# Instruction order in the softmax-attention head loop: placement of the denominator reciprocal on VectorE and of the value and row-max matmuls on TensorE

A Trainium2 kernel in raw Bass, reviewed for correctness before it was run.

## The reference

~~~python
import numpy as np
import jax
import jax.numpy as jnp
def _softmax(x, axis=-1):
    return jax.nn.softmax(x, axis=axis)
def _gelu(x):
    return jax.nn.gelu(x, approximate=True)
def _silu(x):
    return jax.nn.silu(x)
def _sigmoid(x):
    return jax.nn.sigmoid(x)
def _layernorm(x, axis=-1, eps=1e-05):
    m = jnp.mean(x, axis=axis, keepdims=True)
    v = jnp.var(x, axis=axis, keepdims=True)
    return (x - m) / jnp.sqrt(v + eps)
def _scatter_add(tgt, idx, src, axis=0):
    return tgt.at[idx].add(src)
def _segment_sum(src, seg, n):
    return jax.ops.segment_sum(src, seg, n)
kernel_name = 'mk_adaln_d1_jaxref_r8_47ba79'
def setup_inputs(seed: int=0):
    np.random.seed(seed)
    _w = jnp.asarray
    def _L0_attn_setup():
        import jax, jax.numpy as jnp
        import numpy as np
        import math
        B, L, D = (2, 256, 128)
        H, KV, HD = (16, 4, 64)
        GROUPS = H // KV
        ROPE_BASE = 10000.0
        def _alibi_slopes(n_heads):
            def pow2(n):
                start = 2.0 ** (-2.0 ** (-(math.log2(n) - 3)))
                return [start * start ** i for i in range(n)]
            if math.log2(n_heads).is_integer():
                return pow2(n_heads)
            c = 2 ** math.floor(math.log2(n_heads))
            return pow2(c) + _alibi_slopes(2 * c)[0::2][:n_heads - c]
        def _rope_cos_sin(seq_len, dim, dtype):
            inv_freq = 1.0 / ROPE_BASE ** (jnp.arange(0, dim, 2, dtype=jnp.float32) / dim)
            t = jnp.arange(seq_len, dtype=jnp.float32)
            freqs = t[:, None] * inv_freq[None, :]
            emb = jnp.concatenate([freqs, freqs], axis=-1)
            return (jnp.cos(emb).astype(dtype), jnp.sin(emb).astype(dtype))
        def _rotate_half(x):
            x1, x2 = (x[..., :x.shape[-1] // 2], x[..., x.shape[-1] // 2:])
            return jnp.concatenate([-x2, x1], axis=-1)
        key = jax.random.key(seed)
        ks = jax.random.split(key, 5)
        s = 0.02
        return {'x': jax.random.normal(ks[0], (B, L, D), jnp.float32), 'Wq': jax.random.normal(ks[1], (D, H * HD), jnp.float32) * s, 'Wk': jax.random.normal(ks[2], (D, KV * HD), jnp.float32) * s, 'Wv': jax.random.normal(ks[3], (D, KV * HD), jnp.float32) * s, 'Wo': jax.random.normal(ks[4], (H * HD, D), jnp.float32) * s}
    _L0_attn_in = _L0_attn_setup()
    def _L0_ffn_setup():
        import jax, jax.numpy as jnp
        import numpy as np
        DIM = 128
        DEPTH = 2
        HEADS = 8
        DIM_HEAD = 64
        WINDOW = 64
        INNER = HEADS * DIM_HEAD
        HID = int(DIM * 4 * 2 / 3)
        B, N = (2, 1024)
        QK_SCALE = 8.0
        def shift_token(t):
            t1, t2 = jnp.split(t, 2, axis=-1)
            t2 = jnp.pad(t2, ((0, 0), (1, 0), (0, 0)))[:, :-1]
            return jnp.concatenate([t1, t2], axis=-1)
        def l2norm(t):
            return t / jnp.clip(jnp.linalg.norm(t, axis=-1, keepdims=True), 1e-12)
        def rotate_half(x):
            x1, x2 = jnp.split(x, 2, axis=-1)
            return jnp.concatenate([-x2, x1], axis=-1)
        def rotary_xpos(q, k):
            n = q.shape[-2]
            half_idx = jnp.arange(0, DIM_HEAD, 2, dtype=jnp.float32)
            inv_freq = 1.0 / 10000.0 ** (half_idx / DIM_HEAD)
            t = jnp.arange(n, dtype=jnp.float32)
            freqs = t[:, None] * inv_freq[None, :]
            freqs = jnp.concatenate([freqs, freqs], axis=-1)
            base = (half_idx + 0.4 * DIM_HEAD) / (1.4 * DIM_HEAD)
            power = (t - n // 2) / float(WINDOW // 2)
            scale = base[None, :] ** power[:, None]
            scale = jnp.concatenate([scale, scale], axis=-1)
            cos, sin = (jnp.cos(freqs), jnp.sin(freqs))
            q = q * cos * scale + rotate_half(q) * sin * scale
            k = k * cos / scale + rotate_half(k) * sin / scale
            return (q, k)
        def local_attention(q, k, v):
            b, h, n, d = q.shape
            w = n // WINDOW
            bq = q.reshape(b, h, w, WINDOW, d) * QK_SCALE
            bk = k.reshape(b, h, w, WINDOW, d)
            bv = v.reshape(b, h, w, WINDOW, d)
            def look_around(t):
                p = jnp.pad(t, ((0, 0), (0, 0), (1, 0), (0, 0), (0, 0)))
                return jnp.concatenate([p[:, :, :w], p[:, :, 1:]], axis=3)
            bk, bv = (look_around(bk), look_around(bv))
            bt = jnp.arange(n).reshape(w, WINDOW)
            btp = jnp.pad(bt, ((1, 0), (0, 0)), constant_values=-1)
            btk = jnp.concatenate([btp[:w], btp[1:]], axis=1)
            sim = jnp.einsum('bhwid,bhwjd->bhwij', bq, bk)
            i = bt[:, :, None]
            j = btk[:, None, :]
            mask = (i < j) | (i > j + WINDOW) | (j == -1)
            sim = jnp.where(mask, -jnp.finfo(sim.dtype).max, sim)
            attn = jax.nn.softmax(sim, axis=-1)
            out = jnp.einsum('bhwij,bhwjd->bhwid', attn, bv)
            return out.reshape(b, h, n, d)
        def _layer(x, wqkv, qs, ksc, wo, lg, lb, w1, b1, w2, b2):
            b, n, _ = x.shape
            h = shift_token(x)
            qkv = h @ wqkv
            q, k, v = jnp.split(qkv, 3, axis=-1)
            to_heads = lambda t: t.reshape(b, n, HEADS, DIM_HEAD).transpose(0, 2, 1, 3)
            q, k, v = (to_heads(q), to_heads(k), to_heads(v))
            q = l2norm(q) * qs
            k = l2norm(k) * ksc
            q, k = rotary_xpos(q, k)
            o = local_attention(q, k, v)
            o = o.transpose(0, 2, 1, 3).reshape(b, n, INNER)
            x = x + o @ wo
            h = shift_token(x)
            mu = h.mean(-1, keepdims=True)
            var = h.var(-1, keepdims=True)
            h = (h - mu) / jnp.sqrt(var + 1e-05) * lg + lb
            h = h @ w1 + b1
            a, g = jnp.split(h, 2, axis=-1)
            h = a * jax.nn.gelu(g, approximate=False)
            x = x + h @ w2 + b2
            return x
        key = jax.random.key(seed)
        ks = jax.random.split(key, 6)
        return {'x': jax.random.normal(ks[0], (B, N, DIM), jnp.float32), 'wqkv': jax.random.normal(ks[1], (DEPTH, DIM, 3 * INNER), jnp.float32) * 0.02, 'q_scale': jnp.ones((DEPTH, DIM_HEAD), jnp.float32), 'k_scale': jnp.ones((DEPTH, DIM_HEAD), jnp.float32), 'wo': jax.random.normal(ks[2], (DEPTH, INNER, DIM), jnp.float32) * 0.02, 'ln_g': jnp.ones((DEPTH, DIM), jnp.float32), 'ln_b': jnp.zeros((DEPTH, DIM), jnp.float32), 'w1': jax.random.normal(ks[3], (DEPTH, DIM, 2 * HID), jnp.float32) * 0.02, 'b1': jnp.zeros((DEPTH, 2 * HID), jnp.float32), 'w2': jax.random.normal(ks[4], (DEPTH, HID, DIM), jnp.float32) * 0.02, 'b2': jnp.zeros((DEPTH, DIM), jnp.float32)}
    _L0_ffn_in = _L0_ffn_setup()
    _L0_c = _w((lambda *s: np.random.randn(*s).astype(np.float32) * 0.05)(2, 128))
    _L0_wmod = _w((lambda *s: np.random.randn(*s).astype(np.float32) * 0.05)(128, 6 * 128) * 128 ** (-0.5))
    _d = {'L0_attn_x': _L0_attn_in['x'], 'L0_attn_Wq': _L0_attn_in['Wq'], 'L0_attn_Wk': _L0_attn_in['Wk'], 'L0_attn_Wv': _L0_attn_in['Wv'], 'L0_attn_Wo': _L0_attn_in['Wo'], 'L0_ffn_wqkv': _L0_ffn_in['wqkv'], 'L0_ffn_q_scale': _L0_ffn_in['q_scale'], 'L0_ffn_k_scale': _L0_ffn_in['k_scale'], 'L0_ffn_wo': _L0_ffn_in['wo'], 'L0_ffn_ln_g': _L0_ffn_in['ln_g'], 'L0_ffn_ln_b': _L0_ffn_in['ln_b'], 'L0_ffn_w1': _L0_ffn_in['w1'], 'L0_ffn_b1': _L0_ffn_in['b1'], 'L0_ffn_w2': _L0_ffn_in['w2'], 'L0_ffn_b2': _L0_ffn_in['b2'], 'L0_c': _L0_c, 'L0_wmod': _L0_wmod}
    _x0 = _d['L0_attn_x']
    _d['L0_attn_x'] = jax.random.normal(jax.random.fold_in(jax.random.key(seed), 1), (2, 1024, 128), dtype=_x0.dtype)
    del _x0
    return _d
def reference(L0_attn_x, L0_attn_Wq, L0_attn_Wk, L0_attn_Wv, L0_attn_Wo, L0_ffn_wqkv, L0_ffn_q_scale, L0_ffn_k_scale, L0_ffn_wo, L0_ffn_ln_g, L0_ffn_ln_b, L0_ffn_w1, L0_ffn_b1, L0_ffn_w2, L0_ffn_b2, L0_c, L0_wmod):
    def _L0_attn_ref(x, Wq, Wk, Wv, Wo):
        import jax, jax.numpy as jnp
        import numpy as np
        import math
        B, L, D = (2, 256, 128)
        H, KV, HD = (16, 4, 64)
        GROUPS = H // KV
        ROPE_BASE = 10000.0
        def _alibi_slopes(n_heads):
            def pow2(n):
                start = 2.0 ** (-2.0 ** (-(math.log2(n) - 3)))
                return [start * start ** i for i in range(n)]
            if math.log2(n_heads).is_integer():
                return pow2(n_heads)
            c = 2 ** math.floor(math.log2(n_heads))
            return pow2(c) + _alibi_slopes(2 * c)[0::2][:n_heads - c]
        def _rope_cos_sin(seq_len, dim, dtype):
            inv_freq = 1.0 / ROPE_BASE ** (jnp.arange(0, dim, 2, dtype=jnp.float32) / dim)
            t = jnp.arange(seq_len, dtype=jnp.float32)
            freqs = t[:, None] * inv_freq[None, :]
            emb = jnp.concatenate([freqs, freqs], axis=-1)
            return (jnp.cos(emb).astype(dtype), jnp.sin(emb).astype(dtype))
        def _rotate_half(x):
            x1, x2 = (x[..., :x.shape[-1] // 2], x[..., x.shape[-1] // 2:])
            return jnp.concatenate([-x2, x1], axis=-1)
        b, l, _ = x.shape
        q = (x @ Wq).reshape(b, l, H, HD).transpose(0, 2, 1, 3)
        k = (x @ Wk).reshape(b, l, KV, HD).transpose(0, 2, 1, 3)
        v = (x @ Wv).reshape(b, l, KV, HD).transpose(0, 2, 1, 3)
        k = jnp.repeat(k, GROUPS, axis=1)
        v = jnp.repeat(v, GROUPS, axis=1)
        cos, sin = _rope_cos_sin(l, HD, x.dtype)
        q = q * cos + _rotate_half(q) * sin
        k = k * cos + _rotate_half(k) * sin
        attn = jnp.einsum('bhqd,bhkd->bhqk', q, k) / math.sqrt(HD)
        pos = jnp.arange(l)
        rel = (pos[None, :] - pos[:, None]).astype(x.dtype)
        slopes = jnp.asarray(_alibi_slopes(H), dtype=x.dtype)
        attn = attn + slopes[None, :, None, None] * rel[None, None, :, :]
        attn = jax.nn.softmax(attn, axis=-1)
        out = jnp.einsum('bhqk,bhkd->bhqd', attn, v)
        out = out.transpose(0, 2, 1, 3).reshape(b, l, H * HD)
        return out @ Wo
    def _L0_ffn_ref(x, wqkv, q_scale, k_scale, wo, ln_g, ln_b, w1, b1, w2, b2):
        import jax, jax.numpy as jnp
        import numpy as np
        DIM = 128
        DEPTH = 2
        HEADS = 8
        DIM_HEAD = 64
        WINDOW = 64
        INNER = HEADS * DIM_HEAD
        HID = int(DIM * 4 * 2 / 3)
        B, N = (2, 1024)
        QK_SCALE = 8.0
        def shift_token(t):
            t1, t2 = jnp.split(t, 2, axis=-1)
            t2 = jnp.pad(t2, ((0, 0), (1, 0), (0, 0)))[:, :-1]
            return jnp.concatenate([t1, t2], axis=-1)
        def l2norm(t):
            return t / jnp.clip(jnp.linalg.norm(t, axis=-1, keepdims=True), 1e-12)
        def rotate_half(x):
            x1, x2 = jnp.split(x, 2, axis=-1)
            return jnp.concatenate([-x2, x1], axis=-1)
        def rotary_xpos(q, k):
            n = q.shape[-2]
            half_idx = jnp.arange(0, DIM_HEAD, 2, dtype=jnp.float32)
            inv_freq = 1.0 / 10000.0 ** (half_idx / DIM_HEAD)
            t = jnp.arange(n, dtype=jnp.float32)
            freqs = t[:, None] * inv_freq[None, :]
            freqs = jnp.concatenate([freqs, freqs], axis=-1)
            base = (half_idx + 0.4 * DIM_HEAD) / (1.4 * DIM_HEAD)
            power = (t - n // 2) / float(WINDOW // 2)
            scale = base[None, :] ** power[:, None]
            scale = jnp.concatenate([scale, scale], axis=-1)
            cos, sin = (jnp.cos(freqs), jnp.sin(freqs))
            q = q * cos * scale + rotate_half(q) * sin * scale
            k = k * cos / scale + rotate_half(k) * sin / scale
            return (q, k)
        def local_attention(q, k, v):
            b, h, n, d = q.shape
            w = n // WINDOW
            bq = q.reshape(b, h, w, WINDOW, d) * QK_SCALE
            bk = k.reshape(b, h, w, WINDOW, d)
            bv = v.reshape(b, h, w, WINDOW, d)
            def look_around(t):
                p = jnp.pad(t, ((0, 0), (0, 0), (1, 0), (0, 0), (0, 0)))
                return jnp.concatenate([p[:, :, :w], p[:, :, 1:]], axis=3)
            bk, bv = (look_around(bk), look_around(bv))
            bt = jnp.arange(n).reshape(w, WINDOW)
            btp = jnp.pad(bt, ((1, 0), (0, 0)), constant_values=-1)
            btk = jnp.concatenate([btp[:w], btp[1:]], axis=1)
            sim = jnp.einsum('bhwid,bhwjd->bhwij', bq, bk)
            i = bt[:, :, None]
            j = btk[:, None, :]
            mask = (i < j) | (i > j + WINDOW) | (j == -1)
            sim = jnp.where(mask, -jnp.finfo(sim.dtype).max, sim)
            attn = jax.nn.softmax(sim, axis=-1)
            out = jnp.einsum('bhwij,bhwjd->bhwid', attn, bv)
            return out.reshape(b, h, n, d)
        def _layer(x, wqkv, qs, ksc, wo, lg, lb, w1, b1, w2, b2):
            b, n, _ = x.shape
            h = shift_token(x)
            qkv = h @ wqkv
            q, k, v = jnp.split(qkv, 3, axis=-1)
            to_heads = lambda t: t.reshape(b, n, HEADS, DIM_HEAD).transpose(0, 2, 1, 3)
            q, k, v = (to_heads(q), to_heads(k), to_heads(v))
            q = l2norm(q) * qs
            k = l2norm(k) * ksc
            q, k = rotary_xpos(q, k)
            o = local_attention(q, k, v)
            o = o.transpose(0, 2, 1, 3).reshape(b, n, INNER)
            x = x + o @ wo
            h = shift_token(x)
            mu = h.mean(-1, keepdims=True)
            var = h.var(-1, keepdims=True)
            h = (h - mu) / jnp.sqrt(var + 1e-05) * lg + lb
            h = h @ w1 + b1
            a, g = jnp.split(h, 2, axis=-1)
            h = a * jax.nn.gelu(g, approximate=False)
            x = x + h @ w2 + b2
            return x
        for l in range(DEPTH):
            x = _layer(x, wqkv[l], q_scale[l], k_scale[l], wo[l], ln_g[l], ln_b[l], w1[l], b1[l], w2[l], b2[l])
        return x
    x = L0_attn_x
    mod = (_silu(L0_c) @ L0_wmod).reshape(L0_c.shape[0], 6, 1, -1)
    sa, ca, ga, sb, cb, gb = (mod[:, 0], mod[:, 1], mod[:, 2], mod[:, 3], mod[:, 4], mod[:, 5])
    ga = (2 * (ga >= 0) - 1) * jnp.maximum(jnp.abs(ga), 0.25)
    gb = (2 * (gb >= 0) - 1) * jnp.maximum(jnp.abs(gb), 0.25)
    h = _layernorm(x, axis=-1) * (1 + ca) + sa
    x = x + ga * _L0_attn_ref(h, L0_attn_Wq, L0_attn_Wk, L0_attn_Wv, L0_attn_Wo)
    h = _layernorm(x, axis=-1) * (1 + cb) + sb
    x = x + gb * _L0_ffn_ref(h, L0_ffn_wqkv, L0_ffn_q_scale, L0_ffn_k_scale, L0_ffn_wo, L0_ffn_ln_g, L0_ffn_ln_b, L0_ffn_w1, L0_ffn_b1, L0_ffn_w2, L0_ffn_b2)
    return x
_drawn_inputs = setup_inputs
def setup_inputs(seed=0):
    import zlib
    import numpy as np
    out = dict(_drawn_inputs(seed))
    spreads = {'L0_ffn_q_scale': (1.0, 0.6),
     'L0_ffn_k_scale': (1.0, 0.6),
     'L0_ffn_ln_g': (1.0, 0.6),
     'L0_ffn_ln_b': (0.0, 0.8),
     'L0_ffn_b1': (0.0, 0.8),
     'L0_ffn_b2': (0.0, 0.8)}
    factors = {'L0_attn_Wq': 8.0,
     'L0_attn_Wk': 8.0,
     'L0_attn_Wv': 5.036,
     'L0_attn_Wo': 6.061,
     'L0_ffn_wqkv': 8.0,
     'L0_ffn_wo': 8.0,
     'L0_ffn_w1': 8.0,
     'L0_ffn_w2': 8.0}
    for name, (base, spread) in spreads.items():
        noise = np.random.default_rng([zlib.crc32(name.encode()), seed]).standard_normal(out[name].shape)
        drawn = base * np.exp(spread * noise) if base else spread * noise
        out[name] = jnp.asarray(drawn.astype(out[name].dtype))
    for name, factor in factors.items():
        out[name] = (out[name] * factor).astype(out[name].dtype)
    return out
~~~

## The kernel before

This version deadlocked:

~~~text
DeadlockException: Deadlock detected!
simulate(): machine quiescent with 5 timeline(s) still parked — deadlock:
  core 0 I-1691: parked on SemWait { wait: SyncWait { sync_type: semaphore, id: 155, ant_name: Some("inv_done"), wait_mode: sem_ge_imm, wait_value: Some(1), wait_reg: None }, receive_overhead_ns: 0 }
  core 0 I-2069: parked on SemWait { wait: SyncWait { sync_type: semaphore, id: 148, ant_name: Some("exp_done"), wait_mode: sem_ge_imm, wait_value: Some(13), wait_reg: None }, receive_overhead_ns: 8 }
  core 0 I-2522: parked on SemWait { wait: SyncWait { sync_type: semaphore, id: 147, ant_name: Some("qk_done"), wait_mode: sem_ge_imm, wait_value: Some(13), wait_reg: None }, receive_overhead_ns: 4 }
  core 0 I-3738: parked on SemWait { wait: SyncWait { sync_type: semaphore, id: 143, ant_name: Some("max_mm"), wait_mode: sem_ge_imm, wait_value: Some(28), wait_reg: None }, receive_overhead_ns: 11 }
  core 0 I-5123: parked on SemWait { wait: SyncWait { sync_type: semaphore, id: 155, ant_name: Some("inv_done"), wait_mode: sem_ge_imm, wait_value: Some(1), wait_reg: None }, receive_overhead_ns: 12 }
  Core 0: DVE waits for PE, PE waits for DVE.
  Core 0: DVE is stuck at I-3738 (EventSemaphore, just before kernel.py:518): max_mm (Sem143) is 27 and must be >= 28. PE I-5125 (Matmult, kernel.py:578) would add 1, but comes 2 instructions after I-5123, where PE is stuck; 228 more instructions would add to it.
[cut]
~~~

Parts that the change does not touch are left out, as marked.

~~~python
import math
from contextlib import ExitStack
import concourse.bass as bass
import numpy as np
from concourse import mybir
F32 = mybir.dt.float32
F32R = mybir.dt.float32r
ALU = mybir.AluOpType
ACT = mybir.ActivationFunctionType
AX_X = mybir.AxisListType.X
P = 128
B, N, D = 2, 1024, 128
TB = N // P
T = B * TB
H, KV, HD = 16, 4, 64
PAIRS = H // 2
GROUP = H // KV
HEADS = B * H
QW, KW = H * HD, KV * HD
DEPTH, FH, WIN = 2, 8, 64
INNER = FH * HD
HID = int(D * 4 * 2 / 3)
HC = -(-HID // P)
HLAST = HID - (HC - 1) * P
EPS = 1e-5
BIG = 3e38
POOL_SUMS = (0, 1, 2, 4, 6)
DVE_SUMS = (3, 5, 7)
def shape_constants():
# ... lines 30 to 56 left out
    return {
# ... lines 58 to 61 left out
        "slope": np.tile(slopes.astype(f)[None, :], (P, B)),
        "keybias": np.tile(bias.astype(f), (1, B, 1)),
# ... lines 64 to 74 left out
def adaln_block(nc, x, wq, wk, wv, wo, f_wqkv, f_qs, f_ks, f_wo, f_lg, f_lb, f_w1, f_b1, f_w2, f_b2,
                c, wmod, ident_d, rope_d, xpos_d, far_d, slope_d, keybias_d, mask_d, notfirst_d, out):
    qa_d = nc.dram_tensor("qa_scratch", (B, H, P, TB, P), F32, kind="Internal").ap()
    ka_d = nc.dram_tensor("ka_scratch", (B, KV, P, TB, P), F32, kind="Internal").ap()
    kb_d = nc.dram_tensor("kb_scratch", (B, KV, P, TB, P), F32, kind="Internal").ap()
    v_d = nc.dram_tensor("v_scratch", (B, KV, P, TB, HD), F32, kind="Internal").ap()
    inv_d = nc.dram_tensor("inverse_scratch", (2, N), F32, kind="Internal").ap()
    with ExitStack() as whole:
        whole.enter_context(nc.allow_non_contiguous_dma(reason="a few columns of biases"))
        def sb_in(ctx):
            return lambda name, shape, dt=F32: ctx.enter_context(nc.sbuf_tensor(name, shape, dt))
        def sem(name):
            early_sems.append(nc.alloc_semaphore(name))
# ... lines 88 to 90 left out
        psum = whole.enter_context(nc.psum_tensor("psum", [P, 8, 512], F32))
        def banks(a, n=1):
            return psum[:, a:a + n, :].rearrange("p b c -> p (b c)")
        X = sb("X", [P, T, D])
        XF = sb("XF", [P, T, D])
# ... lines 96 to 109 left out
        with ExitStack() as ph:
# ... lines 111 to 164 left out
            NTR = (H + 2 * KV) // 4
            with nc.Block() as block:
# ... lines 167 to 221 left out
                def _(act):
                    act.wait_ge(ld_c, 16)
                    act.activation(ec[:, :], cT[:, :], ACT.Exp, scale=-1.0).then_inc(ec_done, 1)
                    def modulate(t, s):
                        need(act, xT_done, t + 1)
                        if isinstance(t, int) and t == 0:
                            act.wait_ge(mod_step, 9)
                        need(act, qkv_done, t - 1)
# ... lines 230 to 342 left out
                        need(pe, v_copied, t)
                        for n in range(2):
                            pe.matmul(banks(n), hT[:, s, :], w_sb[:, n * 512:(n + 1) * 512], start=True, stop=True)
                        pe.matmul(banks(2)[:, 0:KW], hT[:, s, :], w_sb[:, QW:QW + KW], start=True, stop=True)
                        pe.matmul(ps_v, hT[:, s, :], w_sb[:, QW + KW:], start=True, stop=True).then_inc(qkv_done, 1)
                    def split_transposed(t, s):
                        need(pe, low_done, 2 * t + 2)
                        for g in range(NTR):
                            need(pe, tr_copied, NTR * t + g - 2)
                            for j in range(4):
                                h = 4 * g + j
                                src = qs_[:, s, h, :] if h < H else ks_[:, s, (h - H) // KV, (h - H) % KV, :]
                                last = pe.transpose(banks(4 + g % 3)[:, j * P:(j + 1) * P], src.bitcast(F32),
                                                    ident[:, :])
                            last.then_inc(tr_done, 1)
                    over_tiles([(x_transposed, 0), (project, 0), (split_transposed, 1)])
        mid = ExitStack()
        OT = sb_in(mid)("OT", [P, B, PAIRS, TB, P])
        DQ = N // 4
        with ExitStack() as ph:
            sb = sb_in(ph)
            QA = sb("QA", [P, 4, N], F32R)
            QB = sb("QB", [P, 2, N], F32R)
            KA = sb("KA", [P, 2, N], F32R)
            KB = sb("KB", [P, 2, N], F32R)
            V = sb("V", [P, 2, TB, HD])
            far = sb("far_sb", [P, N])
            slope = sb("slope_sb", [P, HEADS])
            keybias = sb("keybias_sb", [P, HEADS, TB])
            alibi = sb("alibi", [P, 2, N])
            junk = sb("junk", [P, N], mybir.dt.bfloat16)
            M = sb("M", [P, 2, TB])
            mrow = sb("mrow", [TB, 2, P], F32R)
            E = sb("E", [P, 4, N])
            sum_p = sb("sum_p", [P, 2, N])
            sum_d = sb("sum_d", [P, 2, N])
            den_inv = XF[:, 0:DQ // P, :].rearrange("p t d -> p (t d)")
            inv_wide = XF[:, 4:8, :].rearrange("p t d -> p (t d)")
            ones = sb("ones_m", [P, 32])
            ld_const = sem("ld_const")
            ld_qa = [sem(f"ld_qa{s}") for s in range(4)]
            ld_qb = [sem(f"ld_qb{s}") for s in range(2)]
            ld_m = [sem(f"ld_m{s}") for s in range(2)]
            ld_kv = [sem(f"ld_kv{s}") for s in range(2)]
            qb_zeroed = sem("qb_zeroed")
            alibi_done = sem("alibi_done")
            max_mm = sem("max_mm")
            max_done = sem("max_done")
            m_turned = sem("m_turned")
            mrow_done = sem("mrow_done")
            qk_done = sem("qk_done")
            exp_done = sem("exp_done")
            pv_done = sem("pv_done")
            sum_p_done = sem("sum_p_done")
            sum_d_done = sem("sum_d_done")
            den_mm = sem("den_mm")
            inv_out = sem("inv_out")
            inv_in = sem("inv_in")
            inv_done = sem("inv_done")
            o_done = sem("o_done")
            NP, ND = len(POOL_SUMS) - 1, len(DVE_SUMS) - 1
            def scores(s):
                return banks(2 * s, 2)
            ps_max = banks(4, 2)
            with nc.Block() as block:
                @block.sync
                def _(sp):
                    sp.dma_start(far[:, :], far_d[0].partition_broadcast(P)).then_inc(ld_const, 16)
                    sp.dma_start(slope[:, :], slope_d).then_inc(ld_const, 16)
                    sp.dma_start(keybias[:, :, :], keybias_d).then_inc(ld_const, 16)
                    def load_qa(i, s):
                        sp.dma_start(QA[:, s, :].bitcast(F32).rearrange("p (t c) -> p t c", c=P), qa_d[i // H, i % H])\
                            .then_inc(ld_qa[s], 16)
                    def load_qb(i, s):
                        sp.dma_start(QB[0:HD, s, :].bitcast(F32).rearrange("p (t c) -> p t c", c=P), qa_d[i // H, i % H, 0:HD])\
                            .then_inc(ld_qb[s], 16)
                    def load_m(i, s):
                        need(sp, mrow_done, i + 1)
                        sp.dma_start(QB[HD:HD + 1, s, :].bitcast(F32).rearrange("p (t c) -> p t c", c=P),
                                     mrow[:, s, :].bitcast(F32)).then_inc(ld_m[s], 16)
                    def load_kv(g, s):
                        sp.dma_start(KA[:, s, :].bitcast(F32).rearrange("p (t c) -> p t c", c=P), ka_d[g // KV, g % KV])\
                            .then_inc(ld_kv[s], 16)
                        sp.dma_start(KB[:, s, :].bitcast(F32).rearrange("p (t c) -> p t c", c=P), kb_d[g // KV, g % KV])\
                            .then_inc(ld_kv[s], 16)
                        sp.dma_start(V[:, s, :, :], v_d[g // KV, g % KV]).then_inc(ld_kv[s], 16)
                    def spread_inverse(i, s):
                        need(sp, inv_done, i + 1)
                        sp.dma_start(inv_d[s].rearrange("(c n) -> c n", n=DQ), den_inv[0:P:32, :]).then_inc(inv_out, 16)
                        need(sp, inv_out, 16 * (i + 1))
                        need(sp, o_done, 2 * i)
                        for ch in range(2):
                            sp.dma_start(inv_wide[HD * ch:HD * ch + HD, :],
                                         inv_d[s, ch * 512:(ch + 1) * 512].partition_broadcast(HD)).then_inc(inv_in, 16)
                    load_kv(0, 0)
                    for i in range(3):
                        load_qa(i, i)
                    sp.wait_ge(qb_zeroed, 4)
                    load_qb(0, 0)
                    load_m(0, 0)
                    def head(i, u):
                        fixed = isinstance(i, int)
                        need(sp, qk_done, TB * i)
                        if u % GROUP == 0 and not (fixed and i // GROUP + 1 >= HEADS // GROUP):
                            need(sp, pv_done, TB * i)
                            load_kv(i // GROUP + 1, (u // GROUP + 1) % 2)
                        if not (fixed and i + 3 >= HEADS):
                            load_qa(i + 3, (u + 3) % 4)
                        if not (fixed and i + 1 >= HEADS):
                            load_qb(i + 1, (u + 1) % 2)
                            load_m(i + 1, (u + 1) % 2)
                        if i > 0:
                            spread_inverse(i - 1, (i - 1) % 2)
                    for i in range(HEADS):
                        head(i, i % 8)
                    spread_inverse(HEADS - 1, (HEADS - 1) % 2)
                @block.gpsimd
                def _(pool):
                    def head(i, u):
                        s = u % 2
                        need(pool, den_mm, i - 1)
                        for n, k in enumerate(POOL_SUMS[1:]):
                            need(pool, exp_done, TB * i + k + 1)
                            need(pool, sum_p_done, NP * i + n)
                            first = E[:, POOL_SUMS[0], :] if n == 0 else sum_p[:, s, :]
                            pool.tensor_tensor(sum_p[:, s, :], first, E[:, k % 4, :], ALU.add)\
                                .then_inc(sum_p_done, 1)
                    for i in range(HEADS):
                        head(i, i % 8)
                @block.scalar
                def _(act):
                    act.wait_ge(ld_const, 48)
                    def alibi_row(i, s):
                        need(act, max_done, TB * (i - 1))
                        act.activation(alibi[:, s, :], far[:, :], ACT.Identity,
                                       scale=slope[:, bass.ds(i, 1)])\
                            .then_inc(alibi_done, 1)
                    def take_m(i, s):
                        need(act, m_turned, i + 1)
                        need(act, ld_m[s], 16 * (i // 2))
                        act.activation(mrow[:, s, :], banks(5)[0:TB, 0:P], ACT.Copy).then_inc(mrow_done, 1)
                    def head(i, u):
                        fixed = isinstance(i, int)
                        if not (fixed and i + 2 >= HEADS):
                            alibi_row(i + 2, u % 2)
                        for k in range(TB):
                            if k == 3 and not (fixed and i + 1 >= HEADS):
                                take_m(i + 1, (u + 1) % 2)
                            need(act, qk_done, TB * i + k + 1)
                            need(act, pv_done, TB * i + k - 3)
                            j, old = (i, k - 4) if k >= 4 else (i - 1, k + 4)
                            if old in POOL_SUMS:
                                need(act, sum_p_done, NP * j + max(1, POOL_SUMS.index(old)))
                            else:
                                need(act, sum_d_done, ND * j + max(1, DVE_SUMS.index(old)))
                            kb = keybias[:, i, k:k + 1]
                            act.activation(E[:, k % 4, :], scores(k % 2), ACT.Exp, bias=kb).then_inc(exp_done, 1)
                    alibi_row(0, 0)
                    alibi_row(1, 1)
                    take_m(0, 0)
                    for i in range(HEADS):
                        head(i, i % 8)
                @block.vector
                def _(dve):
                    dve.memset(ones[:, :], 1.0).then_inc(qb_zeroed, 1)
                    dve.memset(junk[:, :], 0.0).then_inc(qb_zeroed, 1)
                    dve.wait_ge(qb_zeroed, 2)
                    for s in range(2):
                        dve.tensor_copy(QB[HD:P, s, :], junk[HD:P, :]).then_inc(qb_zeroed, 1)
                    def max_step(i, s, k):
                        need(dve, max_mm, TB * i + k + 1)
                        if k == 0:
                            need(dve, alibi_done, i + 1)
                            need(dve, m_turned, i - 1)
                        need(dve, max_done, TB * i + k)
                        dve.tensor_tensor_reduce(junk[:, :], ps_max, alibi[:, s, :], -1.0, BIG, ALU.add, ALU.min,
                                                 M[:, s, k:k + 1]).then_inc(max_done, 1)
                    def sum_step(i, s, n):
                        k = DVE_SUMS[n + 1]
                        need(dve, exp_done, TB * i + k + 1)
                        need(dve, sum_d_done, ND * i + n)
                        if n == 0:
                            need(dve, den_mm, i - 1)
                        first = E[:, DVE_SUMS[0] % 4, :] if n == 0 else sum_d[:, s, :]
                        dve.tensor_tensor(sum_d[:, s, :], first, E[:, k % 4, :], ALU.add).then_inc(sum_d_done, 1)
                    def invert(i):
                        need(dve, den_mm, i + 1)
                        need(dve, inv_out, 16 * i)
                        dve.reciprocal(den_inv[:, :], banks(4)[:, 0:DQ]).then_inc(inv_done, 1)
                    def divide(i, u):
                        need(dve, inv_in, 32 * (i + 1))
                        need(dve, pv_done, TB * (i + 1))
                        for ch in range(2):
                            a, r = HD * ch, HD * (u % 2)
                            dst = OT[r:r + HD, i // H, (i % H) // 2, 4 * ch:4 * ch + 4, :].rearrange("p t c -> p (t c)")
                            dve.tensor_tensor(dst, banks(6 + u % 2)[a:a + HD, :], inv_wide[a:a + HD, :], ALU.mult)\
                                .then_inc(o_done, 1)
                    def head(i, u):
                        fixed = isinstance(i, int)
                        for k in range(TB):
                            if not (fixed and i + 2 >= HEADS):
                                max_step(i + 2, u % 2, k)
                            if k == 0 and not (fixed and i == 0):
                                sum_step(i - 1, (u - 1) % 2, 1)
                            if k == 3 and not (fixed and i == 0):
                                invert(i - 1)
                            if k == 7 and not (fixed and i == 0):
                                divide(i - 1, (u - 1) % 8)
                            if k == 6:
                                sum_step(i, u % 2, 0)
                    for i in range(2):
                        for k in range(TB):
                            max_step(i, i, k)
                    for i in range(HEADS):
                        head(i, i % 8)
                    sum_step(HEADS - 1, (HEADS - 1) % 2, 1)
                    invert(HEADS - 1)
                    divide(HEADS - 1, (HEADS - 1) % 8)
                @block.tensor
                def _(pe):
                    pe.wait_ge(qb_zeroed, 4)
                    def max_step(i, u, k):
                        s, g = u % 4, (u // GROUP) % 2
                        if k == 0:
                            need(pe, ld_qa[s], 16 * (i // 4 + 1))
                            if u % GROUP == 0:
                                need(pe, ld_kv[g], 48 * (i // 8 + 1))
                            need(pe, mrow_done, 1 if not isinstance(i, int) or i >= 2 else 0)
                        need(pe, max_done, TB * i + k)
                        if k == 3:
                            if not isinstance(i, int) or i >= 3:
                                need(pe, inv_done, i - 2)
                            if not isinstance(i, int) or i >= 2:
                                need(pe, mrow_done, i)
                        for ch in range(2):
                            last = pe.matmul(banks(4 + ch), QA[:, s, k * P:(k + 1) * P],
                                             KA[:, g, ch * 512:(ch + 1) * 512], start=True, stop=True)
                        last.then_inc(max_mm, 1)
                    def turn_m(i, s):
                        need(pe, max_done, TB * (i + 1))
                        pe.transpose(banks(5)[0:TB, 0:P], M[:, s, :], ident[:, :]).then_inc(m_turned, 1)
                    def qk_step(i, u, k):
                        g = (u // GROUP) % 2
                        if k == 0:
                            need(pe, ld_qb[u % 2], 16 * (i // 2 + 1))
                            need(pe, ld_m[u % 2], 16 * (i // 2 + 1))
                        need(pe, exp_done, TB * i + k - 1)
                        for ch in range(2):
                            pe.matmul(scores(k % 2)[:, ch * 512:(ch + 1) * 512], KA[:, g, k * P:(k + 1) * P],
                                      QA[:, u % 4, ch * 512:(ch + 1) * 512], start=True, stop=False)
                        for ch in range(2):
                            last = pe.matmul(scores(k % 2)[:, ch * 512:(ch + 1) * 512], KB[:, g, k * P:(k + 1) * P],
                                             QB[:, u % 2, ch * 512:(ch + 1) * 512], start=False, stop=True)
                        last.then_inc(qk_done, 1)
                    def pv_step(i, u, k):
                        g = (u // GROUP) % 2
                        need(pe, exp_done, TB * i + k + 1)
                        if k == 0:
                            need(pe, o_done, 2 * (i - 1))
                        for ch in range(2):
                            last = pe.matmul(banks(6 + u % 2)[HD * ch:HD * ch + HD, :], V[:, g, k, :],
                                             E[:, k % 4, ch * 512:(ch + 1) * 512], start=(k == 0), stop=(k == TB - 1))
                        last.then_inc(pv_done, 1)
                    def denominators(i, s):
                        need(pe, sum_p_done, NP * (i + 1))
                        need(pe, sum_d_done, ND * (i + 1))
                        for n, part in enumerate((sum_p, sum_d)):
                            for c in range(4):
                                last = pe.matmul(banks(4)[32 * c:32 * c + 32, 0:DQ], ones[:, :],
                                                 part[:, s, c * DQ:(c + 1) * DQ], start=(n == 0), stop=(n == 1))
                        last.then_inc(den_mm, 1)
                    def head(i, u):
                        fixed = isinstance(i, int)
                        for k in range(TB):
                            qk_step(i, u, k)
                            if k == 3:
                                if fixed and i + 2 >= HEADS:
                                    need(pe, mrow_done, i + 1)
                                    need(pe, inv_done, i - 1)
                                need(pe, max_done, min(TB * (i + 2) + 3, TB * HEADS) if fixed else TB * (i + 2) + 3)
                                if not (fixed and i == 0):
                                    denominators(i - 1, (u - 1) % 2)
                                if not (fixed and i + 1 >= HEADS):
                                    turn_m(i + 1, (u + 1) % 2)
                            if not (fixed and i + 2 >= HEADS):
                                max_step(i + 2, (u + 2) % 8, k)
                            if k > 0:
                                pv_step(i, u, k - 1)
                            elif not (fixed and i == 0):
                                pv_step(i - 1, (u - 1) % 8, TB - 1)
                    for i in range(2):
                        for k in range(TB):
                            max_step(i, i, k)
                    need(pe, max_done, 2 * TB)
                    turn_m(0, 0)
                    for i in range(HEADS):
                        head(i, i % 8)
                    pv_step(HEADS - 1, (HEADS - 1) % 8, TB - 1)
                    pe.wait_ge(inv_done, HEADS - 1)
                    denominators(HEADS - 1, (HEADS - 1) % 2)
        with ExitStack() as ph:
            sb = sb_in(ph)
            ot = sb("ot", [P, 2, PAIRS, P])
            y = sb("y", [P, 2, D])
            bn = sb("bn_o", [P, 2, 6])
            mv = sb("mv_o", [P, 2, 2])
            rstd = sb("rstd_o", [P, 2, 1])
            var_eps = sb("var_eps_o", [P, 2, 1])
            xn = sb("xn_o", [P, 2, D])
            def osem(name):
                return ph.enter_context(nc.semaphore(name))
            staged = osem("staged")
            proj_done = osem("proj_done")
            res_step = osem("res_step")
            rstd_done = osem("rstd_done_o")
            eps_done = osem("eps_done_o")
            mod_step = osem("mod_step_o")
            early_sems.remove(loaded_late)
            nc.clear_and_free_semaphores(early_sems)
            with nc.Block() as block:
                @block.gpsimd
                def _(pool):
                    def ln_rstd(t, s):
                        need(pool, res_step, 4 * t + 4)
                        need(pool, mod_step, 3 * (t - 1))
                        pool.tensor_scalar(var_eps[:, s, :], mv[:, s, 1:2], EPS, None, ALU.add).then_inc(eps_done, 1)
                        need(pool, eps_done, t + 1)
                        pool.tensor_tensor(rstd[:, s, :], var_eps[:, s, :], minus_half[:, 0:1], ALU.pow).then_inc(rstd_done, 1)
                    over_tiles([(ln_rstd, 0)])
                @block.scalar
                def _(act):
                    def stage(t, s):
                        need(act, proj_done, t - 1)
                        act.activation(ot[:, s, :, :], OT[:, t // TB, :, t % TB, :], ACT.Copy).then_inc(staged, 1)
                    over_tiles([(stage, 0)])
                @block.tensor
                def _(pe):
                    pe.wait_ge(loaded_late, 16 * len(late_loads))
                    def project(t, s):
                        need(pe, staged, t + 1)
                        need(pe, res_step, 4 * (t - 2) + 1)
                        for j in range(PAIRS):
                            last = pe.matmul(banks(s)[:, 0:D], ot[:, s, j, :], wo_sb[:, j, :],
                                             start=(j == 0), stop=(j == PAIRS - 1))
                        last.then_inc(proj_done, 1)
                    over_tiles([(project, 0)])
                @block.vector
                def _(dve):
                    def residual(t, s):
                        need(dve, proj_done, t + 1)
                        dve.tensor_tensor(y[:, s, :], banks(s)[:, 0:D], rows[:, t // TB, ga, :], ALU.mult)\
                            .then_inc(res_step, 1)
                        dve.wait_ge(res_step, 4 * t + 1)
                        dve.tensor_tensor(X[:, t, :], X[:, t, :], y[:, s, :], ALU.add).then_inc(res_step, 1)
                        dve.wait_ge(res_step, 4 * t + 2)
                        dve.bn_stats(bn[:, s, :], X[:, t, :]).then_inc(res_step, 1)
                        dve.wait_ge(res_step, 4 * t + 3)
                        dve.bn_aggr(mv[:, s, :], bn[:, s, :]).then_inc(res_step, 1)
                    def modulate(t, s):
                        need(dve, rstd_done, t + 1)
                        dve.tensor_scalar(xn[:, s, :], X[:, t, :], mv[:, s, 0:1], rstd[:, s, :],
                                          ALU.subtract, ALU.mult).then_inc(mod_step, 1)
                        dve.wait_ge(mod_step, 3 * t + 1)
                        dve.tensor_tensor(xn[:, s, :], xn[:, s, :], rows[:, t // TB, cbr, :], ALU.mult)\
                            .then_inc(mod_step, 1)
                        dve.wait_ge(mod_step, 3 * t + 2)
                        dve.tensor_tensor(XF[:, t, :], xn[:, s, :], rows[:, t // TB, sbr, :], ALU.add)\
                            .then_inc(mod_step, 1)
                    over_tiles([(residual, 0), (modulate, 1)])
        mid.close()
        fsb = sb_in(whole)
        XA = fsb("XA", [P, T, D])
        XS = fsb("XS", [P, T, D // 2])
        for l in range(DEPTH):
            local_attention_phase(nc, l, psum, X, XF, XA, XS, ident, minus_half, fw_qkv, fw_o, f_qs, f_ks, xpos_d,
                                  mask_d)
            mlp_phase(nc, l, psum, X, XF, XA, XS, ident, minus_half, fw_1, fw_2, fb_1, f_ln, rows, out)
def local_attention_phase(nc, l, psum, X, XF, XA, XS, ident, minus_half, fw_qkv, fw_o, f_qs, f_ks, xpos_d,
                          mask_d):
    def banks(a, n=1):
        return psum[:, a:a + n, :].rearrange("p b c -> p (b c)")
    with ExitStack() as ph:
        def sb(name, shape, dt=F32):
            return ph.enter_context(nc.sbuf_tensor(f"{name}_a{l}", shape, dt))
        def sem(name):
            return ph.enter_context(nc.semaphore(f"{name}_a{l}"))
        NH = 2 * FH
        HR = 8
        xpos = sb("xpos", [P, TB, 2, 2, HD])
        scale_row = sb("scale_row", [P, 2, HD])
        mask = sb("mask", [P, 2, 2 * WIN])
        hT = sb("hT", [P, HR, P + 1])
        raw = sb("raw", [P, 2, NH, HD])
        sq = sb("sq", [P, NH, HD])
        ss = sb("ss", [P, 2, NH])
        ss_up = sb("ss_up", [P, 2, NH])
        rinv = sb("rinv", [P, 2, NH])
        t1 = sb("t1", [P, NH, HD])
        t2 = sb("t2", [P, 2, NH, HD])
        qk = sb("qk", [P, 2, NH, HD])
        v = sb("v", [P, 2, INNER])
        vp = sb("vp", [P, 2, INNER])
        qT = sb("qT", [P, 2, FH // 2, P])
        kT = sb("kT", [P, 2, FH // 2, WIN + P])
        S = sb("S", [P, 2, FH, 2 * WIN])
        nmax = sb("nmax", [P, 2, FH])
        E = sb("E", [P, 2, FH, 2 * WIN])
        den = sb("den", [P, 2, FH])
        den_inv = sb("den_inv", [P, 2, FH])
        EN = sb("EN", [P, 2, FH, 2 * WIN])
        ET = sb("ET", [P, 2, FH, P])
        oT = sb("oT", [P, 2, FH // 2, P])
        ld = sem("ld")
        cleared = sem("cleared")
        tab_done = sem("tab_done")
        x_turned = sem("x_turned")
        hT_done = sem("hT_done")
        qk_proj = sem("qk_proj")
        raw_done = sem("raw_done")
        sq_done = sem("sq_done")
        ss_done = sem("ss_done")
        up_done = sem("up_done")
        rinv_done = sem("rinv_done")
        sin_done = sem("sin_done")
        cos_done = sem("cos_done")
        sum_done = sem("sum_done")
        qk_done = sem("qk_done")
        qk_turned = sem("qk_turned")
        qkT_done = sem("qkT_done")
        scores_done = sem("scores_done")
        max_done = sem("max_done")
        exp_done = sem("exp_done")
        inv_done = sem("inv_done")
        norm_done = sem("norm_done")
        e_turned = sem("e_turned")
        eT_done = sem("eT_done")
        v_proj = sem("v_proj")
        v_done = sem("v_done")
        vp_in = [sem("vp_in0"), sem("vp_in1")]
        pv_done = sem("pv_done")
        oT_done = sem("oT_done")
        out_proj = sem("out_proj")
        xa_done = sem("xa_done")
        ps_qk = banks(0, 2).rearrange("p (h d) -> p h d", d=HD)
        ps_x = banks(7)[:, 0:P]
        PROJECT, NORMS, FINISH, SCORES, SOFTMAX, TURN_E, PV, OUT = 1, 2, 3, 4, 5, 6, 7, 8
        with nc.Block() as block:
            @block.sync
            def _(sp):
                xs = xpos_d.rearrange("(t p) s (q d) -> p t s q d", p=P, d=HD)
                for t in range(TB):
                    sp.dma_start(xpos[:, t], xs[:, t]).then_inc(ld, 16)
                sp.dma_start(scale_row[:, 0, :], f_qs[l].partition_broadcast(P)).then_inc(ld, 16)
                sp.dma_start(scale_row[:, 1, :], f_ks[l].partition_broadcast(P)).then_inc(ld, 16)
                sp.dma_start(mask[:, :, :], mask_d[:, 0:2, :]).then_inc(ld, 16)
                sp.wait_ge(cleared, 1)
                def shift_v(t, s):
                    need(sp, v_done, t + 1)
                    need(sp, pv_done, t - 1)
                    sp.dma_start(vp[0:WIN, s, :], v[WIN:P, 1 - s, :]).then_inc(vp_in[s], 16)
                    sp.dma_start(vp[WIN:P, s, :], v[0:WIN, s, :]).then_inc(vp_in[s], 16)
                over_tiles([(shift_v, 0)])
                for s in range(2):
                    sp.wait_ge(vp_in[s], 32 * (T // 2))
            @block.gpsimd
            def _(pool):
                def square(t, s):
                    need(pool, raw_done, t + 1)
                    need(pool, ss_done, t)
                    pool.tensor_tensor(sq[:, :, :], raw[:, s], raw[:, s], ALU.mult).then_inc(sq_done, 1)
                def sin_part(t, s):
                    need(pool, sum_done, 2 * (t - 1))
                    sin = xpos[:, t % TB, 1, :, :][:, :, None, :].to_broadcast([P, 2, FH, HD])
                    pool.tensor_tensor(t2[:, s].rearrange("p (q h) d -> p q h d", q=2),
                                       raw[:, s].rearrange("p (q h) d -> p q h d", q=2), sin, ALU.mult)\
                        .then_inc(sin_done, 1)
                def inverse_norms(t, s):
                    need(pool, ss_done, t + 1)
                    pool.tensor_scalar(ss_up[:, s, :], ss[:, s, :], 1e-24, None, ALU.max).then_inc(up_done, 1)
                    need(pool, up_done, t + 1)
                    need(pool, qk_done, t - 1)
                    pool.tensor_tensor(rinv[:, s, :], ss_up[:, s, :], minus_half[:, 0:NH], ALU.pow)\
                        .then_inc(rinv_done, 1)
                pool.wait_ge(tab_done, 1)
                over_tiles([(square, NORMS), (sin_part, NORMS), (inverse_norms, NORMS)])
            @block.scalar
            def _(act):
                act.wait_ge(cleared, 1)
                def take_oT(t, s):
                    need(act, pv_done, t + 1)
                    need(act, out_proj, t - 1)
# ... lines 834 to 999 left out
def mlp_phase(nc, l, psum, X, XF, XA, XS, ident, minus_half, fw_1, fw_2, fb_1, f_ln, rows, out):
    def banks(a, n=1):
        return psum[:, a:a + n, :].rearrange("p b c -> p (b c)")
    with ExitStack() as ph:
        def sb(name, shape, dt=F32):
            return ph.enter_context(nc.sbuf_tensor(f"{name}_m{l}", shape, dt))
        def sem(name):
            return ph.enter_context(nc.semaphore(f"{name}_m{l}"))
# ... lines 1008 to 1135 left out
_INS = ['L0_attn_x', 'L0_attn_Wq', 'L0_attn_Wk', 'L0_attn_Wv', 'L0_attn_Wo', 'L0_ffn_wqkv', 'L0_ffn_q_scale',
        'L0_ffn_k_scale', 'L0_ffn_wo', 'L0_ffn_ln_g', 'L0_ffn_ln_b', 'L0_ffn_w1', 'L0_ffn_b1', 'L0_ffn_w2',
        'L0_ffn_b2', 'L0_c', 'L0_wmod']
_OUTS = [((B, N, D), 'float32')]
def kernel(**inputs):
# ... lines 1141 to 1145 left out
    for name, a in given.items():
        arrays[f"in_{name}_dram"] = a
        args.append(nc.dram_tensor(f"in_{name}_dram", a.shape, mybir.dt.from_np(a.dtype), kind="ExternalInput").ap())
    for i, (shape, dtype) in enumerate(_OUTS):
        args.append(nc.dram_tensor(f"out_{i}_dram", shape, mybir.dt.from_np(np.dtype(dtype)),
# ... lines 1151 to 1155 left out
~~~

## The change

The attention block pipelines 32 heads: row maxima are computed two heads ahead in PSUM banks 4 and 5, and those banks are lent briefly to the denominators and to the transposed maxima. The change makes VectorE invert the previous head's denominators at step 3 before it takes that step's row maximum, matching the order in which TensorE hands bank 4 over. TensorE also issues each value matmul before the look-ahead max matmul, so the current head's work goes first. The arithmetic is unchanged.

~~~diff
--- before.py
+++ after.py
@@ -539,14 +539,14 @@
                                 .then_inc(o_done, 1)
                     def head(i, u):
                         fixed = isinstance(i, int)
                         for k in range(TB):
+                            if k == 3 and not (fixed and i == 0):
+                                invert(i - 1)
                             if not (fixed and i + 2 >= HEADS):
                                 max_step(i + 2, u % 2, k)
                             if k == 0 and not (fixed and i == 0):
                                 sum_step(i - 1, (u - 1) % 2, 1)
-                            if k == 3 and not (fixed and i == 0):
-                                invert(i - 1)
                             if k == 7 and not (fixed and i == 0):
                                 divide(i - 1, (u - 1) % 8)
                             if k == 6:
                                 sum_step(i, u % 2, 0)
@@ -623,14 +623,14 @@
                                 if not (fixed and i == 0):
                                     denominators(i - 1, (u - 1) % 2)
                                 if not (fixed and i + 1 >= HEADS):
                                     turn_m(i + 1, (u + 1) % 2)
-                            if not (fixed and i + 2 >= HEADS):
-                                max_step(i + 2, (u + 2) % 8, k)
                             if k > 0:
                                 pv_step(i, u, k - 1)
                             elif not (fixed and i == 0):
                                 pv_step(i - 1, (u - 1) % 8, TB - 1)
+                            if not (fixed and i + 2 >= HEADS):
+                                max_step(i + 2, (u + 2) % 8, k)
                     for i in range(2):
                         for k in range(TB):
                             max_step(i, i, k)
                     need(pe, max_done, 2 * TB)
~~~

## The check

The check is the build for the chip, then a run in the instruction-level simulator with its race detector on. The run must end, and the outputs must be finite and agree with the reference within bounds. The ways it can end:

A. it passes
B. a data race: two accesses to the same memory (SBUF, PSUM or DRAM) that nothing orders, a PSUM bank conflict among them
C. a semaphore race: a wait that different increments can meet, or an increment or clear that is not ordered with a wait and can change what the wait sees
D. deadlock or hang: instructions wait on each other for ever, whether the build finds the cycle, the simulator stops, or the run times out
E. NaN or inf turns up in an output or on the way
F. wrong values: finite, but they differ from the reference by more than the check allows
G. a read of memory that was never written or still holds another tile's data, or an access out of bounds
H. the build refuses the kernel: no space, an operand or instruction that the hardware rules do not allow, or a check of the builder such as low-precision accumulation
I. the chip stops the program with an error

## The review, before the run

**The reported cycle.** In head 1, TensorE stood in `max_step(3, 3, 3)` at `need(pe, inv_done, i - 2)`, which asks for 1. VectorE stood at `max_mm` >= 28 for the same step, ahead of `invert(0)`. Now `invert(i - 1)` comes first at k == 3. It needs `den_mm` >= i, which `denominators(i - 1)` supplies earlier in TensorE's k == 3. That in turn needs `max_done` >= 8(i+2)+3, which VectorE reached at k == 2.

**Other waits at k == 3 of head i.**
- `sum_d_done` >= 2i comes from VectorE's k == 0 `sum_step`. `sum_p_done` >= 4i comes from GpSimd's previous head.
- `inv_out` >= 16(i-1) comes from SP's head i-1.
- `mrow_done` >= i+2 comes from `take_m(i + 1)`, which ScalarE runs after exp(i,2). It needs `turn_m(i + 1)`, which TensorE issued before `pv_step(i, u, 2)`.

**The moved `pv_step`.** It waits for `exp_done` >= 8i+k.
- At k = 6, exp(i,5) needs GpSimd's first sum.
- At k = 7, exp(i,6) needs GpSimd's second sum.
- At the next head's k = 0, exp(i,7) needs `sum_d_done` >= 2i+1. VectorE issues that after `max_step(i+2, 6)`, which TensorE has already fed.
- `pv_step(i, 0)` needs `o_done` >= 2(i-1). That is `divide(i-2)`, at VectorE head i-1, k = 7.

No wait points back at a later instruction.

**Tail.** For i = 30 and 31, `need(pe, inv_done, i - 1)` asks for 29 and 30, and `mrow_done` for 31 and 32; all are produced. `max_done` is capped at 256. After the loop, `inv_done` >= 31 is met in VectorE head 31, then `denominators(31)`, `invert(31)` and `divide(31)` follow in order.

**PSUM.**
- Bank 4: max writes, VectorE reads, denominators, reciprocal, then max(…,3) after `inv_done`. Every handover has a wait.
- Bank 5: `turn_m` after `max_done`, ScalarE read, next max write after `mrow_done`.
- Banks 0–3: `exp_done` >= 8i+k-1 frees the pair used two steps before.
- Banks 6 and 7 alternate and are freed by `o_done`.
- Denominators start four groups in one bank at partitions 32c. The Trainium skill's PSUM page makes a start clear only the quadrants written, so these groups do not disturb each other. The two 64-row halves in `pv_step` are safe for the same reason.

**SBUF and DRAM.**
- E slots: exp waits for `pv_done` 8i+k-3 and for the exact sum that read the old slot. Slot 3, for example, waits for 2i+1 before exp 7 and 2i+2 before the next exp 3.
- `sum_p` and `sum_d`: `den_mm` >= i-1 protects the two slots.
- `den_inv`: `inv_out` >= 16i. `inv_wide`: `o_done` >= 2i before the load, `inv_in` 32(i+1) before the read.
- `inv_d[s]`: its rewrite waits for an `invert` that follows the `divide` which consumed the old read.
- `QA`, `QB`, `KA`, `KB` and `V` reloads wait on `qk_done` or `pv_done` of the last user. `M`, `mrow` and `alibi` have slot waits.
- After the first maximum step, `junk` is rewritten only behind `max_done`.

**Semaphores.** Each counter has a single producer engine or DMA queue. Multi-DMA counters are awaited at full totals (48 and 32), and the next increments follow the earlier wait.

**Values.** Row 32c of the reciprocal covers queries 256c to 256c+255. The flattening through `inv_d` and the 512-wide broadcast match the halves in `divide`. Denominators are positive sums of exponentials. The move changes no arithmetic.

**Later code.** In the output projection, the `res_step` and `mod_step` counts and slot reuse hold. The feed-forward phases are mostly not shown, and the previous run never got there.

**Least trust.** The bank 4 and 5 handover at k == 3 deserves the least, followed by `nc.clear_and_free_semaphores(early_sems)`, which depends on the block boundary to order the last increments.

Chances: A 76%, B 6%, C 4%, D 6%, E 1%, F 4%, G 1%, H 1%, I 1%.
Forecast: A

## The result

The version passed the check.

## Why

**The old cycle.** The earlier run decides this part. `max_mm` >= 28 is the wait of `max_step(3, 1, 3)`, since 8·3 + 3 + 1 = 28, so VectorE was in head 1 at k == 3.
- On VectorE, that `max_step` stood before `invert(0)` in code order.
- On TensorE, head 1 at k == 3 issues `denominators(0)`, then `turn_m(2)`, then `max_step(3, 3, 3)`. The last one meets `need(pe, inv_done, i - 2)`, which asks for 1, before its matmuls.

VectorE therefore waited for matmuls behind TensorE's wait, and TensorE waited for an `invert` behind VectorE's wait. The count in the report agrees: 27 increments were made, one comes from I-5125 and 228 follow, which totals 256 = 32 heads × 8 steps.

**Why the new order is free of it.** `invert(i - 1)` now stands between `max_step(i + 2, u % 2, 2)` and `max_step(i + 2, u % 2, 3)`.
- `denominators(i - 1)` waits for `max_done` >= 8(i + 2) + 3. The step for k == 2 gives that value, and it is ahead of `invert` on VectorE.
- `invert` waits for `den_mm` >= i, which TensorE produces ahead of its own wait on `inv_done`.

The position is tight on both sides. Placed after the k == 3 maximum, it gives the run above. Placed before the k == 2 maximum, it would wait for denominators that themselves wait for that maximum (not run).

**Bank 4.** Its users follow one another: row-max matmuls, VectorE's reduction, denominators, reciprocal, row-max matmuls again. `need(pe, max_done, ...)` precedes the denominators, and `need(pe, inv_done, i - 2)` precedes the next overwrite. Without the second wait the deadlock would also vanish, but in the old order `max_mm` would put the overwrite ahead of the reciprocal, which would then read scores in place of denominators (not run).

**Bank 5.** Inside the head loop the transposed maxima are written after the same `max_done` wait. ScalarE copies them in `take_m`, and `need(pe, mrow_done, i)` holds the next row-max matmul until then.

**The moved value matmul.** `pv_step(i, u, k - 1)` now comes before `max_step(i + 2, ..., k)`, so any exponential it needs must not depend on that maximum. Three of these exponentials wait directly for a VectorE sum. exp(i, 1), needed at k == 2, waits for `sum_d_done` >= 2i - 1, which VectorE supplies at k == 6 of head i - 1. The other two are closer.
- At k == 4 it needs exp(i, 3), which waits for `sum_d_done` >= 2i. VectorE supplies it at k == 0 of head i, after a maximum TensorE fed at k == 0.
- At k == 0 of the next head it needs exp(i, 7), which waits for `sum_d_done` >= 2i + 1. VectorE supplies it at k == 6 of head i, after a maximum TensorE fed at k == 6.

**Values.** Neither move alters an operand. Accumulation in banks 6 and 7 still runs from k == 0 to k == 7, and the row-max matmuls write banks 4 and 5, so the swap cannot mix the two groups.

**What is not settled.** By reading, the VectorE move alone breaks the cycle, and the TensorE move only changes which work goes first. No run with just one of them is shown. The left-out parts are covered only by the pass.

## On a chip

Nothing shown ran on a chip. The handover of banks 4 and 5 rests on the semaphore waits in the code. The four denominator groups sharing bank 4 also rely on a start flag clearing only the 32-partition quadrants it writes, which the Trainium skill's page "PSUM — Partial Sum Buffer" reports as measured on trn2.

## The review in hindsight

The forecast was right. The deciding step was to place `invert(i - 1)` against both neighbours: "It needs `den_mm` >= i, which `denominators(i - 1)` supplies earlier in TensorE's k == 3. That in turn needs `max_done` >= 8(i+2)+3, which VectorE reached at k == 2." That shows the old cycle gone; the review's next list checks the `inv_out` and `mrow_done` waits at the same step.

One gap is real. For the moved `pv_step` the review traced k = 6, k = 7 and the next head's k = 0, then wrote "No wait points back at a later instruction." It did not trace k == 2, where exp(i, 1) waits for a sum from head i - 1, or k == 4, where exp(i, 3) depends on VectorE's second sum of the previous head through `need(act, sum_d_done, ND * j + max(1, DVE_SUMS.index(old)))`. With j = i - 1 and old = 7 this asks for 2i, met at VectorE's k == 0, so the conclusion holds.

The review treats the two moves under separate headings but does not say that, by reading, the VectorE move alone answers the reported deadlock.

## What to carry to other kernels

When two in-order engines hand one PSUM bank back and forth, write both instruction lists for one trip side by side. Each wait must be met by an instruction that does not itself stand behind a wait for something later in the waiting engine's list. The waits on and ahead of that instruction, on any engine, must pass the same test. After moving a wait, check both neighbours of its new place: here one step later deadlocked in the earlier run, and by reading one step earlier would deadlock too. Repair the order and leave the wait that guards the reuse of the bank in place.
